# Per-batch slot schedule, reworked tail of the last batch's output projection, and final waits on the sync queue

A Trainium2 kernel in raw Bass, reviewed for correctness before it was run.

## The reference

~~~python
import numpy as np
import jax
import jax.numpy as jnp
def _softmax(x, axis=-1):
    return jax.nn.softmax(x, axis=axis)
def _gelu(x):
    return jax.nn.gelu(x, approximate=True)
def _silu(x):
    return jax.nn.silu(x)
def _sigmoid(x):
    return jax.nn.sigmoid(x)
def _layernorm(x, axis=-1, eps=1e-05):
    m = jnp.mean(x, axis=axis, keepdims=True)
    v = jnp.var(x, axis=axis, keepdims=True)
    return (x - m) / jnp.sqrt(v + eps)
def _scatter_add(tgt, idx, src, axis=0):
    return tgt.at[idx].add(src)
def _segment_sum(src, seg, n):
    return jax.ops.segment_sum(src, seg, n)
kernel_name = 'mk_prb_d1_jaxref_r8_34d001'
def setup_inputs(seed: int=0):
    np.random.seed(seed)
    _w = jnp.asarray
    def _L0_attn_setup():
        import jax, jax.numpy as jnp
        import numpy as np
        B, T, D = (1, 256, 512)
        H, G = (32, 8)
        HD = D // H
        REP = H // G
        KV_DIM = 2 * HD * G
        key = jax.random.key(seed)
        k0, k1, k2, k3 = jax.random.split(key, 4)
        x = jax.random.normal(k0, (B, T, D), dtype=jnp.float32)
        Wq = jax.random.normal(k1, (D, D), dtype=jnp.float32) * 0.02
        Wkv = jax.random.normal(k2, (D, KV_DIM), dtype=jnp.float32) * 0.02
        Wo = jax.random.normal(k3, (D, D), dtype=jnp.float32) * 0.02
        bo = jnp.zeros((D,), dtype=jnp.float32)
        return {'x': x, 'Wq': Wq, 'Wkv': Wkv, 'Wo': Wo, 'bo': bo}
    _L0_attn_in = _L0_attn_setup()
    def _L0_ffn_setup():
        import jax, jax.numpy as jnp
        import numpy as np
        H = 512
        I = 256
        E = 16
        TOPK = 4
        SI = 256
        key = jax.random.key(seed)
        ks = jax.random.split(key, 9)
        s = 0.02
        return {'hidden_states': jax.random.normal(ks[0], (2, 256, H), dtype=jnp.float32), 'gate_w': jax.random.normal(ks[1], (E, H), dtype=jnp.float32) * s, 'bias': jnp.zeros((E,), dtype=jnp.float32), 'Wg': jax.random.normal(ks[2], (E, I, H), dtype=jnp.float32) * s, 'Wu': jax.random.normal(ks[3], (E, I, H), dtype=jnp.float32) * s, 'Wd': jax.random.normal(ks[4], (E, H, I), dtype=jnp.float32) * s, 'Sg': jax.random.normal(ks[5], (SI, H), dtype=jnp.float32) * s, 'Su': jax.random.normal(ks[6], (SI, H), dtype=jnp.float32) * s, 'Sd': jax.random.normal(ks[7], (H, SI), dtype=jnp.float32) * s}
    _L0_ffn_in = _L0_ffn_setup()
    _d = {'L0_attn_x': _L0_attn_in['x'], 'L0_attn_Wq': _L0_attn_in['Wq'], 'L0_attn_Wkv': _L0_attn_in['Wkv'], 'L0_attn_Wo': _L0_attn_in['Wo'], 'L0_attn_bo': _L0_attn_in['bo'], 'L0_ffn_gate_w': _L0_ffn_in['gate_w'], 'L0_ffn_bias': _L0_ffn_in['bias'], 'L0_ffn_Wg': _L0_ffn_in['Wg'], 'L0_ffn_Wu': _L0_ffn_in['Wu'], 'L0_ffn_Wd': _L0_ffn_in['Wd'], 'L0_ffn_Sg': _L0_ffn_in['Sg'], 'L0_ffn_Su': _L0_ffn_in['Su'], 'L0_ffn_Sd': _L0_ffn_in['Sd']}
    _x0 = _d['L0_attn_x']
    _d['L0_attn_x'] = jax.random.normal(jax.random.fold_in(jax.random.key(seed), 1), (4, 256, 512), dtype=_x0.dtype)
    del _x0
    return _d
def reference(L0_attn_x, L0_attn_Wq, L0_attn_Wkv, L0_attn_Wo, L0_attn_bo, L0_ffn_gate_w, L0_ffn_bias, L0_ffn_Wg, L0_ffn_Wu, L0_ffn_Wd, L0_ffn_Sg, L0_ffn_Su, L0_ffn_Sd):
    def _L0_attn_ref(x, Wq, Wkv, Wo, bo):
        import jax, jax.numpy as jnp
        import numpy as np
        B, T, D = (1, 256, 512)
        H, G = (32, 8)
        HD = D // H
        REP = H // G
        KV_DIM = 2 * HD * G
        b, t, d = x.shape
        q = jnp.dot(x, Wq).reshape(b, t, H, HD).transpose(0, 2, 1, 3)
        kv = jnp.dot(x, Wkv).reshape(b, t, G, 2, HD).transpose(2, 3, 0, 1, 4)
        k, v = (kv[:, 0], kv[:, 1])
        k = jnp.broadcast_to(k[:, :, None], (G, b, REP, t, HD)).reshape(b, H, t, HD)
        v = jnp.broadcast_to(v[:, :, None], (G, b, REP, t, HD)).reshape(b, H, t, HD)
        scores = jnp.einsum('bhqd,bhkd->bhqk', q, k)
        causal = jnp.triu(jnp.ones((t, t), dtype=bool), 1)
        scores = jnp.where(causal[None, None], -jnp.inf, scores)
        weights = jax.nn.softmax(scores * (1.0 / HD ** 0.5), axis=-1)
        ctx = jnp.einsum('bhqk,bhkd->bhqd', weights, v)
        ctx = ctx.transpose(0, 2, 1, 3).reshape(b, t, d)
        return jnp.dot(ctx, Wo) + bo
    def _L0_ffn_ref(hidden_states, gate_w, bias, Wg, Wu, Wd, Sg, Su, Sd):
        import jax, jax.numpy as jnp
        import numpy as np
        H = 512
        I = 256
        E = 16
        TOPK = 4
        SI = 256
        orig_shape = hidden_states.shape
        x = hidden_states.reshape(-1, orig_shape[-1])
        scores = jax.nn.sigmoid(x @ gate_w.T) + bias
        topk_w, topk_idx = jax.lax.top_k(scores, TOPK)
        topk_w = topk_w / (jnp.sum(topk_w, axis=-1, keepdims=True) + 1e-20)
        cw = jnp.sum(jax.nn.one_hot(topk_idx, E, dtype=x.dtype) * topk_w[..., None], axis=1)
        g = jnp.einsum('th,eih->eti', x, Wg)
        u = jnp.einsum('th,eih->eti', x, Wu)
        z = jax.nn.silu(g) * u
        zw = z * cw.T[:, :, None]
        out = jnp.einsum('eti,ehi->th', zw, Wd)
        out = out + jax.nn.silu(x @ Sg.T) * (x @ Su.T) @ Sd.T
        return out.reshape(orig_shape)
    x = L0_attn_x
    xn = _layernorm(x, axis=-1)
    x = x + _L0_attn_ref(xn, L0_attn_Wq, L0_attn_Wkv, L0_attn_Wo, L0_attn_bo) + _L0_ffn_ref(xn, L0_ffn_gate_w, L0_ffn_bias, L0_ffn_Wg, L0_ffn_Wu, L0_ffn_Wd, L0_ffn_Sg, L0_ffn_Su, L0_ffn_Sd)
    return x
_drawn_inputs = setup_inputs
def setup_inputs(seed=0):
    import zlib
    import numpy as np
    out = dict(_drawn_inputs(seed))
    spreads = {'L0_attn_bo': (0.0, 0.1), 'L0_ffn_bias': (0.0, 0.53)}
    factors = {'L0_attn_Wq': 8.0,
     'L0_ffn_gate_w': 4.329,
     'L0_ffn_Wg': 3.313,
     'L0_ffn_Wu': 3.262,
     'L0_ffn_Wd': 3.241}
    for name, (base, spread) in spreads.items():
        noise = np.random.default_rng([zlib.crc32(name.encode()), seed]).standard_normal(out[name].shape)
        drawn = base * np.exp(spread * noise) if base else spread * noise
        out[name] = jnp.asarray(drawn.astype(out[name].dtype))
    for name, factor in factors.items():
        out[name] = (out[name] * factor).astype(out[name].dtype)
    return out
~~~

## The kernel before

This version passed the check below.

Parts that the change does not touch are left out, as marked.

~~~python
from contextlib import ExitStack
import concourse.bass as bass
from concourse import mybir
F32 = mybir.dt.float32
F32R = mybir.dt.float32r
BF16 = mybir.dt.bfloat16
F16 = mybir.dt.float16
I32 = mybir.dt.int32
ALU = mybir.AluOpType
ACT = mybir.ActivationFunctionType
AX = mybir.AxisListType
P = 128
B, T, D = 4, 256, 512
NTOK = B * T
NT = NTOK // P
KD = D // P
H, G = 32, 8
HD = D // H
REP = H // G
QT = T // P
NE, TOPK, FI = 16, 4, 256
FK = FI // P
NSLOT = (TOPK * NTOK + (NE - TOPK) + NE * (P - 1)) // P
BESIDE = ((0, 1), (2,), (3,), (4, 5), (6,), (7, 8), (9,), (10, 11))
SPS = sum(len(s) for s in BESIDE)
assert B * SPS == NSLOT + 1 and SPS % 2 == 0
NCOL = 1 + NSLOT
WCOLS = KD * 2 * FI + FK * D
GUC = KD * 2 * FI
PARTS = (slice(0, GUC), slice(GUC, WCOLS))
HALVES = (slice(0, GUC // 2), slice(GUC // 2, GUC))
STEPS = HALVES + PARTS[1:]
VG = G * HD + NE
TERMS = ((0, 0), (1, 0), (2, 0), (0, 1), (1, 1), (0, 2))
QROWS = len(TERMS) * HD
MROWS = 2
VCOL = 3 * HD + 1
QF = H * HD // P
UNITS = 2 + 2 * B
EARLY = 4
WARM = 18
MAXIMA_AT = {2: 0, 3: 1, 4: 2, 5: 3}
SHARED = 1
SCALE = HD ** -0.5
BIG = 1.0e30
EPS = 1e-5
# ... lines 47 to 54 left out
def block_program(nc, x, wqk, wvg, wo, bo, ebias, wexp, out):
    xn_rows = nc.dram_tensor("xn_rows", [NTOK + P, D], F32, kind="Internal").ap()
    q_parts = nc.dram_tensor("q_parts", [B, HD, 3, H, T], BF16, kind="Internal").ap()
    k_parts = nc.dram_tensor("k_parts", [HD, 3, G, NTOK], BF16, kind="Internal").ap()
    ctx = ExitStack()
    with ctx:
        def sb(name, shape, dt):
            return ctx.enter_context(nc.sbuf_tensor(name, shape, dt))
        def sem(name):
            return ctx.enter_context(nc.semaphore(name))
# ... lines 65 to 68 left out
        with nc.sbuf_tensor("wqk_sb", [P, KD, (H + G) * HD], F32) as wqk_sb:
# ... lines 70 to 158 left out
        psum = ctx.enter_context(nc.psum_tensor("psum", [P, 8, 512], F32))
        def bank(i, cols=512):
            return psum[:, i, 0:cols]
        def sems(names):
# ... lines 163 to 183 left out
        xg_in = [sem(f"xg_in{i}") for i in range(3)]
        y_out = [sem(f"y_out{i}") for i in range(2)]
        xn_stored = [sem(f"xn_stored{i}") for i in range(2)]
        parts_out = [sem(f"parts_out{i}") for i in range(2)]
        packed = [sem(f"packed{i}") for i in range(2)]
        packed_next, ones_next, z_out = sem("packed_next"), sem("ones_next"), sem("z_out")
        def arrivals(e):
            return e // 2 + 1 + e % 2
        PACK = 6 * 16
        def unit_parts(u):
            return slice(2 * (u % 2), 2 * (u % 2) + 2)
        def units_out(u):
            return 32 + 32 * (u // 2)
        def unit_bank(u):
            return min(u, 3) if u != EARLY else 0
        GU, XT, DN, PV = 5, 6, 7, 4
        GUB = (GU, 3)
        ZB, NM = 3, 2
        WO = (PV, 2)
        TRB = (0, 1, GU, XT)
        block = ctx.enter_context(nc.Block())
        HALF = (range(0, NT // 2), range(NT // 2, NT))
        def col(c, h):
            return sm[:, c, HALF[h].start:HALF[h].stop]
        def beside_down(b, g, j):
            return j == BESIDE[g][0] and len(BESIDE[g]) == 2 and g % 4 != 3 and not (b and j == 0)
        def pack_half(eng, half, b):
            heads = slice(H // 2 * half, H // 2 * (half + 1))
            groups = slice(G // 2 * half, G // 2 * (half + 1))
            for part, (first, terms) in enumerate(((0, 3), (3, 2), (5, 1))):
                rows = slice(HD * first, HD * (first + terms))
                eng.dma_start(q_pack[rows, heads, :].rearrange("r h t -> r (h t)"),
                              q_parts[b, :, 0:terms, heads, :].rearrange("r c h t -> r c (h t)")).then_inc(packed[half], 16)
                eng.dma_start(k_pack[rows, groups, :].rearrange("r c t -> r (c t)"),
                              k_parts[:, part, 2 * b + half, :].rearrange("r (a n) -> r a n", a=1)
                              .broadcast_to([HD, terms, NTOK])).then_inc(packed[half], 16)
        def pack_one(eng, i, b):
            part, first, terms = ((0, 0, 3), (1, 3, 2), (2, 5, 1))[i // 2]
            rows = slice(HD * first, HD * (first + terms))
            if i % 2 == 0:
                eng.dma_start(q_packs[b % 2][rows].rearrange("r h t -> r (h t)"),
                              q_parts[b, :, 0:terms, :, :].rearrange("r c h t -> r c (h t)")).then_inc(packed_next, 16)
            else:
                eng.dma_start(k_packs[b % 2][rows].rearrange("r c t -> r (c t)"),
                              k_parts[:, part, 2 * b:2 * b + 2, :].rearrange("r (c a) n -> r c (a n)", c=1)
                              .broadcast_to([HD, terms, 2 * NTOK])).then_inc(packed_next, 16)
        def q_rows(b, f):
            return q_parts[b, :, :, P // HD * f:P // HD * (f + 1), :].rearrange("r c h t -> h r c t")
        @block.sync
        def _(sp):
# ... lines 234 to 267 left out
            for t in range(NT):
# ... lines 269 to 277 left out
                if t == 3:
                    sp.wait_ge(ws_low, len(STEPS))
                    for part, cols in enumerate(PARTS):
                        sp.dma_start(wraw[:, 1, cols], wexp[1, :, cols]).then_inc(we_in[part][1], 16)
# ... lines 282 to 294 left out
            for e in range(2, NE):
# ... lines 296 to 299 left out
                if e == 3:
                    sp.wait_ge(table_ps, 2)
                    sp.dma_start(wo_sb[:, :, :], wo).then_inc(wo_in, 16)
                if e > 2:
                    announce(1, e - 2)
                announce(0, e)
                if e == 2:
                    for i in range(3, 6):
                        pack_one(sp, i, 1)
                if e > 2:
                    load(1, e - 1)
            announce(1, NE - 2)
            load(1, NE - 1)
            announce(1, NE - 1)
        @block.gpsimd
        def _(pool):
            own = Steps(pool, pool_step)
            pool.sem_inc(exp_done, 1)
            own.did(nc.gpsimd.memset(ident[:, :], 0.0))
            own.wait()
            own.did(nc.gpsimd.affine_select(out=ident[:, :], in_=ident[:, :], compare_op=ALU.not_equal, fill=1.0, base=0,
                                            pattern=[[-1, P]], channel_multiplier=1))
            own.wait()
            pool.sem_inc(const_ready, 1)
            own.did(nc.gpsimd.memset(ident_b[:, :], 0.0))
            own.did(nc.gpsimd.memset(mask_b[:, :], 0.0))
            own.did(nc.gpsimd.memset(before_b[:, :], 1.0))
# ... lines 327 to 347 left out
            pool.sem_inc(const_ready, 1)
            pool.wait_ge(small_in, 32)
            half_rows = NTOK + P // 2
            pool.dma_start(out[NTOK:half_rows, :], bo_sb[0:P // 2, :]).then_inc(y_out[0], 16)
            pool.dma_start(out[half_rows:NTOK + P, :], bo_sb[P // 2:P, :]).then_inc(y_out[1], 16)
            pool.dma_start(xn_rows[NTOK:NTOK + P, :], bo_sb[:, :]).then_inc(att_out, 16)
            def third_part(u):
                pool.wait_ge(mid_done, u + 1)
                nc.gpsimd.tensor_tensor(parts[:, 2, unit_parts(u), :].rearrange("p f t -> p (f t)"), rest[u % 2],
                                        parts[:, 1, unit_parts(u), :].rearrange("p f t -> p (f t)"),
# ... lines 358 to 360 left out
            for k in range(TOPK):
                if k % 2 == 0:
                    third_part(EARLY + k // 2)
                pool.wait_ge(cols_set, k + 1)
                for c in range(2):
                    nc.gpsimd.tensor_tensor(col_token[:, k, :, c], at_col[:, k],
# ... lines 367 to 374 left out
            def value_rest(c):
                pool.wait_ge(v_high, c + 1)
                pool.wait_ge(v_rest, c)
                nc.gpsimd.tensor_tensor(val, val, val_part[c], ALU.subtract).then_inc(v_rest, 1)
            for u in range(EARLY + 3, UNITS):
                third_part(u)
                if u < UNITS - 1:
                    value_rest(u - EARLY - 3)
            pool.wait_ge(att_out, 16)
            pool.wait_ge(gates_set, 3 * TOPK)
            pool.wait_ge(tab_ready, 1)
            for each in xn_stored:
                pool.wait_ge(each, 8 * NT)
            def rows_of(s):
                return bass.IndirectOffsetOnAxis(ap=tab[:, s + 1, 0:1].bitcast(I32), axis=0)
            def gather(s):
                if s >= 3:
                    pool.wait_ge(xt_ps, s - 2)
                nc.gpsimd.indirect_dma_start(out=rows_in[s % 3], out_offset=None, in_=xn_rows,
                                             in_offset=rows_of(s)).then_inc(xg_in[s % 3], 16)
            def add_rows(s):
                par = s % 2
                pool.wait_ge(y_sb, s + 2)
                pool.wait_ge(y_out[1 - par], 16 + (16 * ((s - 1) // 2 + 1) if s else 0))
                if s > SPS and s % SPS in (1, 2):
                    pool.wait_ge(att_out, 32 * (s // SPS) + (0 if s % SPS == 1 else 16))
                nc.gpsimd.indirect_dma_start(out=out, out_offset=rows_of(s), in_=rows_out[s % 3], in_offset=None,
                                             compute_op=ALU.add).then_inc(y_out[par], 16)
            def add_attention(b, qt):
                pool.wait_ge(att_sb, QT * b + qt + 2)
                newest = SPS * (b + 1) + qt if b < B - 1 else NSLOT - 1
                pool.wait_ge(y_out[newest % 2], 16 + 16 * (newest // 2 + 1))
                pool.dma_start(out[T * b + P * qt:T * b + P * (qt + 1), :], att[:, qt, :], accum_op=ALU.add).then_inc(att_out, 16)
            def sequence(b, last):
                for g in range(G):
                    for j in BESIDE[g]:
                        if SPS * b + j + 4 < NSLOT:
                            gather(SPS * b + j + 4)
                        if b and j in (3, 4):
                            add_attention(b - 1, j - 3)
                        s = SPS * b + j
                        if s >= 2:
                            add_rows(s - 2)
                if last:
                    add_rows(NSLOT - 1)
                    for qt in range(QT):
                        add_attention(b, qt)
            pool.wait_ge(proj_ps, UNITS)
            pool.wait_ge(lo_done, UNITS)
            nc.gpsimd.memset(k_packs[1][QROWS:P], 1.0).then_inc(ones_next, 1)
            for s in range(4):
                gather(s)
            pool.wait_ge(ones_next, 1)
            pool.wait_ge(att_out, 16)
            for each in stored:
                pool.wait_ge(each, 8 * NT)
            for b in range(B):
                sequence(b, b == B - 1)
            pool.wait_ge(att_out, 16 * QT * B + 16)
        @block.scalar
        def _(act):
            S = nc.scalar.activation
            act.sem_inc(y_sb, 1)
            act.sem_inc(w_high[0], 1)
            def square_root(h):
                act.wait_ge(sqrt_in, h + 1)
                S(col(1, h), col(0, h), ACT.Sqrt).then_inc(sqrt_done, 1)
            square_root(0)
            def xs_high_part(n):
                act.wait_ge(xnT_sb, n + 1)
                S(xgT[:, n % 2, 0, :, :], xT[:, :, n * P:(n + 1) * P], ACT.Copy).then_inc(xs_high, 1)
            def ws_high_part(i):
                act.wait_ge(we_in[i // 2][1], 16)
                S(wsplit[:, SHARED, 0, STEPS[i]], wraw[:, 1, STEPS[i]], ACT.Copy).then_inc(ws_high, 1)
            for t in range(NT + 1):
                if t < NT:
                    act.wait_ge(xnT_ps, t + 1)
                    S(xT[:, :, t * P:(t + 1) * P], bank(TRB[t % 4]).rearrange("p (k n) -> p k n", k=KD),
                      ACT.Copy).then_inc(xnT_sb, 1)
                if t:
                    act.wait_ge(vg_ps, t)
                    S(vg_sb[:, t - 1, :], bank(2 + (t - 1) % 2, VG), ACT.Copy).then_inc(vg_done, 1)
                if t == 2:
                    square_root(1)
# ... lines 459 to 469 left out
            def high_part(u):
# ... lines 471 to 473 left out
                S(parts[:, 0, unit_parts(u), :], bank(unit_bank(u)).rearrange("p (f t) -> p f t", f=2),
                  ACT.Copy).then_inc(hi_done, 1)
            def middle_part(u):
                act.wait_ge(rem_done, u + 1)
                S(parts[:, 1, unit_parts(u), :], rest[u % 2].rearrange("p (f t) -> p f t", f=2),
                  ACT.Copy).then_inc(mid_done, 1)
            ws_high_part(1)
            ws_high_part(2)
# ... lines 482 to 484 left out
            def tanh(n, par):
                act.wait_ge(gu_ps, n + 1)
                if n >= 2:
                    act.wait_ge(z_done, n - 1)
                S(th[:, par, :], bank(GUB[par] if n >= NT else GU, FI), ACT.Tanh, scale=0.5).then_inc(th_done, 1)
            def z_high(n, par, source=ZB):
                act.wait_ge(zt_ps, n + 1)
                S(zT[:, par, 0, :, :], bank(source, FI).rearrange("p (k n) -> p k n", k=FK),
                  ACT.Copy).then_inc(zt_high, 1)
            def z_rows(s):
                par = s % 2
                act.wait_ge(zt_ps, NT + s + 1)
                if s >= 2:
                    act.wait_ge(zt_sb, NT + s - 1)
                S(zf[:, par, :, :], bank(GUB[par], FI).rearrange("p (k n) -> p k n", k=FK), ACT.Copy).then_inc(z_out, 1)
                act.wait_ge(z_out, s + 1)
                S(zT[:, par, 0, :, :], zf[:, par, :, :], ACT.Copy).then_inc(zt_high, 1)
            def x_high(s, par):
                act.wait_ge(xt_ps, s + 1)
                S(xgT[:, par, 0, :, :], bank(XT).rearrange("p (k n) -> p k n", k=KD), ACT.Copy).then_inc(xt_high, 1)
            def weights_high(place, number, cols, part):
                act.wait_ge(w_ready[part], number)
                S(wsplit[:, place, 0, cols], wraw[:, place, cols], ACT.Copy).then_inc(w_high[part], 1)
            def first_in(s):
                return act.value_load(where[0:1, 2, s + 1:s + 2], min_val=0, max_val=NE)
# ... lines 510 to 519 left out
            def y_evac(s):
                par = s % 2
                act.wait_ge(dn_ps, NT + s + 1)
                if s >= 3:
                    act.wait_ge(y_out[1 - par], 16 + 16 * ((s - 3) // 2 + 1))
                S(rows_out[s % 3], bank(DN), ACT.Copy, scale=tab[:, s + 1, 1:2]).then_inc(y_sb, 1)
            def minus_maxima(idx, half):
                act.wait_ge(nmT_ps, idx + 1)
                S(negmT[:, :], psum[0:MROWS * QT * H // 2, NM, 0:P], ACT.Copy).then_inc(nmT_sb, 1)
                act.wait_ge(nmT_sb, idx + 1)
                act.dma_start(q_packs[idx // 2 % 2][QROWS:QROWS + MROWS, H // 2 * half:H // 2 * (half + 1), :]
                              .rearrange("p h (q c) -> p (h q) c", q=QT),
                              negmT[:, :]).then_inc(nm_in, 16)
            def value_part(c):
                if c:
                    act.wait_ge(v_rest, c)
                S(val_part[c], val, ACT.Copy).then_inc(v_high if c < 2 else v_ready, 1)
            for n in range(NT):
                if n:
# ... lines 539 to 559 left out
                act.wait_ge(each, 8 * NT)
            for i in range(2):
                act.wait_ge(parts_out[i], units_out(UNITS - 2 + i))
            def numerators(b, g):
                act.wait_ge(st_ps, G * b + g + 1)
                act.wait_ge(lo16_done, G * b + g + 1)
                S(pexp[:, g % 2, :], psum[:, 0:3, :].rearrange("p a n -> p (a n)"), ACT.Exp,
                  scale=SCALE).then_inc(exp_done, 1)
            def high16(b, g):
                act.wait_ge(exp_done, G * b + g + 2)
                act.wait_ge(pv_ps, G * b + g + 1)
                S(phi[:, g % 2, :], pexp[:, g % 2, :], ACT.Copy).then_inc(hi16_done, 1)
            def context_evac(b, qt, source):
                    act.wait_ge(ct_ps, QT * b + qt + 1)
                    S(ctxT[:, qt, :, :], bank(source).rearrange("p (k n) -> p k n", k=KD), ACT.Copy).then_inc(ct_sb, 1)
            def sequence(b, last, ahead):
                for g in range(G):
                    for j in BESIDE[g]:
                        s, par = SPS * b + j, j % 2
                        here, number = ahead
                        if j == BESIDE[g][0]:
                            numerators(b, g)
                        if j == BESIDE[g][-1] and (g == 3 or g == 7 and not last):
                            minus_maxima(2 * b + (g // 4 + 1), 1 - g // 4)
                        if s + 1 < NSLOT:
                            x_high(s + 1, 1 - par)
                        if s + 1 < NSLOT:
                            gate_up_high(number)
                        if s < NSLOT:
                            tanh(NT + s, par)
                        ahead = number, first_in(s + 2) if s + 2 < NSLOT else None
                        down_first = beside_down(b, g, j)
                        if s >= 2 and down_first:
                            y_evac(s - 2)
                        if s:
                            z_rows(s - 1)
                        if b and j == 0:
                            context_evac(b - 1, 0, PV)
                        if s >= 2 and not down_first:
                            y_evac(s - 2)
                        if b and j == 0:
                            context_evac(b - 1, 1, PV)
                        if j == BESIDE[g][0]:
                            high16(b, g)
                        if 0 < s < NSLOT:
                            down_high(here)
                        if 0 < b < B - 1 and j < 6:
                            pack_one(act, j, b + 1)
                if last:
                    y_evac(NSLOT - 1)
                    for qt in range(QT):
                        context_evac(b, qt, qt)
                return ahead
            ahead = None, first_in(1)
            for b in range(B):
                ahead = sequence(b, b == B - 1, ahead)
        @block.vector
        def _(dve):
            own = Steps(dve, dve_step)
            V = nc.vector
            def op(ins):
                own.did(ins)
                own.wait()
            dve.sem_inc(lo16_done, 2)
# ... lines 624 to 775 left out
            def slot_gates():
                dve.wait_ge(table_ps, 2)
                op(V.tensor_copy(tab_f[:, 1, :], psum[:, PV, 2 * NCOL:3 * NCOL]))
                op(V.tensor_tensor(tab_f[:, 2, :], tab_f[:, 1, :], psum[:, PV, 3 * NCOL:4 * NCOL], ALU.add))
                V.tensor_tensor(tab[:, :, 1], tab_f[:, 2, :], psum[:, PV, 4 * NCOL:5 * NCOL], ALU.add).then_inc(tab_ready, 1)
            def slot_experts():
                by_slot = [P, NCOL, NE]
# ... lines 783 to 792 left out
            def shared_out(n):
                dve.wait_ge(dn_ps, n + 1)
                dve.wait_ge(base_in[n % 2], 16 * (n // 2 + 1))
                if n >= 2:
                    dve.wait_ge(stored[n % 2], 16 * (n // 2))
                V.tensor_tensor(ysb[:, n % 2, :], base[:, n % 2, :], bank(DN), ALU.add).then_inc(shared_done, 1)
            def z_low(n, par, source=ZB):
                dve.wait_ge(zt_high, n + 1)
                V.tensor_tensor(zT[:, par, 1, :, :], bank(source, FI).rearrange("p (k n) -> p k n", k=FK),
# ... lines 802 to 807 left out
            def maxima(m, g):
                for qt in range(QT):
                    dve.wait_ge(max_ps, QT * m + qt + 1)
                    s_ = (psum[:, 1:3, :] if qt else psum[:, 0:1, :]).rearrange("p a (r n) -> p (a r) n", n=(qt + 1) * P)
                    V.tensor_reduce(negm[:, g // 4, 0, REP * (g % 4):REP * (g % 4) + REP, qt], s_, AX.X, ALU.max,
                                    negate=True).then_inc(negm_done, 1)
                if g % 4 == 3:
                    dve.wait_ge(negm_done, QT * (m + 1))
# ... lines 816 to 866 left out
            def low16(b, g):
                dve.wait_ge(hi16_done, G * b + g + 1)
                V.tensor_tensor(plo[:, g % 2, :], pexp[:, g % 2, :], phi[:, g % 2, :], ALU.subtract).then_inc(lo16_done, 1)
            def context(b, g):
                i = G * b + g
                dve.wait_ge(pv_ps, i + 3)
                sums = bank(PV, QT * REP * VCOL).rearrange("p (c n) -> p c n", c=QT * REP)
                own.did(V.reciprocal(den[:, :], sums[:, :, VCOL - 1]))
                V.tensor_reduce(csum[:, :, :], sums[:, :, 0:3 * HD].rearrange("p c (j d) -> p c d j", j=3), AX.X,
# ... lines 876 to 878 left out
                V.tensor_tensor(ctxs[:, :, g * REP * HD:(g + 1) * REP * HD].rearrange("p a (r d) -> p a r d", r=REP),
                                csum[:, :, :].rearrange("p (a r) d -> p a r d", a=QT),
                                den[:, :].rearrange("p (a r c) -> p a r c", a=QT, c=1).broadcast_to([P, QT, REP, HD]),
                                ALU.mult).then_inc(ctx_done, 1)
                dve.wait_ge(ctx_done, i + 1)
            def attention_out(b, qt, source):
                dve.wait_ge(wo_ps, QT * b + qt + 1)
                if qt == 0:
                    dve.wait_ge(att_out, 16 * QT * b + 16)
                V.tensor_tensor(att[:, qt, :], bank(source), bo_sb[:, :], ALU.add).then_inc(att_sb, 1)
            def sequence(b, last, ahead):
                for g in range(G):
                    for j in BESIDE[g]:
                        s, first = SPS * b + j, j == BESIDE[g][0]
                        before, here, number = ahead
                        if s + 1 < NSLOT:
                            x_low(s + 1, 1 - j % 2)
                        if b and j == 2:
                            attention_out(b - 1, 1, PV)
                        if not first and g:
                            context(b, g - 1)
                        with_maxima = first and not (last and g >= 4)
                        if with_maxima and g % 4 == 3:
                            maxima(G * b + (g + 4), (g + 4) % G)
                        if s + 1 < NSLOT:
                            gate_up_low(number)
                        if with_maxima and g % 4 != 3 and not beside_down(b, g, j):
                            maxima(G * b + (g + 4), (g + 4) % G)
                        if s < NSLOT:
                            gated(NT + s, j % 2)
                        if s:
                            z_rest(s - 1)
                        if 1 < s <= NSLOT:
                            down_low_of(before)
                        if with_maxima and beside_down(b, g, j):
                            maxima(G * b + (g + 4), (g + 4) % G)
                        if b and j == 1:
                            attention_out(b - 1, 0, PV)
                        ahead = here, number, first_in(s + 2) if s + 2 < NSLOT else None
                        if first:
                            if g and len(BESIDE[g]) == 1:
                                context(b, g - 1)
                            low16(b, g)
                context(b, G - 1)
                if last:
                    for qt in range(QT):
                        attention_out(b, qt, WO[qt])
                return ahead
            dve.wait_ge(slots_known, 1)
            down_low(0, 1)
            ahead = None, None, first_in(1)
            for b in range(B):
                ahead = sequence(b, b == B - 1, ahead)
        @block.tensor
        def _(pe):
            MM, TR = nc.tensor.matmul, nc.tensor.transpose
# ... lines 935 to 937 left out
            for i in range(WARM):
                TR(bank(DN, P), ident[:, :], ident[:, :])
            for t in range(NT + 1):
                if t < NT:
# ... lines 942 to 1000 left out
            def gate_up(par, place):
                split_product(bank(GU), lambda a, k: xgT[:, par, a, k, :], place, 0, KD).then_inc(gu_ps, 1)
            def slot_gate_up(s, place, number):
                pe.wait_ge(w_low[0], 2 * number)
                pe.wait_ge(xt_sb, s + 1)
                if s >= 2:
                    pe.wait_ge(z_out, s - 1)
                split_product(bank(GUB[s % 2]), lambda a, k: xgT[:, s % 2, a, k, :], place, 0, KD).then_inc(gu_ps, 1)
            def slot_down(s, place, number):
                pe.wait_ge(w_low[1], number)
                if s:
                    pe.wait_ge(y_sb, s + 1)
                down(NT + s, s % 2, place)
            def z_transpose(n, par, to=ZB):
                pe.wait_ge(z_done, n + 1)
                for k in range(FK):
                    last = TR(psum[:, to, k * P:(k + 1) * P], zz[:, par, k * P:(k + 1) * P], ident[:, :])
                last.then_inc(zt_ps, 1)
            def down(n, par, place):
                pe.wait_ge(zt_sb, n + 1)
                split_product(bank(DN), lambda a, k: zT[:, par, a, k, :], place, GUC, FK).then_inc(dn_ps, 1)
            def scores_for_max(b, m, g):
                for qt in range(QT):
# ... lines 1024 to 1033 left out
                    last.then_inc(max_ps, 1)
            def maxima_transpose(steps, half, to=NM):
                pe.wait_ge(negm_split, steps // 4)
                TR(psum[0:MROWS * QT * H // 2, to, 0:P], negm[:, half].rearrange("p c h q -> p (c h q)"),
# ... lines 1038 to 1046 left out
            for n in range(NT):
# ... lines 1048 to 1051 left out
                if EARLY + n < UNITS:
                    pe.wait_ge(rem_done, 1 if n == 0 else EARLY + n - (n == 1))
                    project(EARLY + n)
                if n in MAXIMA_AT:
# ... lines 1056 to 1095 left out
            def scores(b, g, max_steps):
                h0 = REP * g
                pe.wait_ge(exp_done, G * b + g + 1)
                pe.wait_ge(negm_done, 2 * max_steps)
                if g % 4 == 0:
# ... lines 1101 to 1107 left out
                for pr in range(2):
                    MM(psum[:, pr, :].rearrange("p (h t) -> p h t", h=2)[:, :, 0:P], mask_b[:, :],
                       ident_b[:, :].rearrange("p (a n) -> p a n", a=1).broadcast_to([P, 2, P]),
                       start=False, stop=True, skip_group_check=True)
                MM(psum[:, 2, :].rearrange("p (h t) -> p h t", h=REP), mask_b[:, :],
                   ident_b[:, :].rearrange("p (a n) -> p a n", a=1).broadcast_to([P, REP, P]),
                   start=False, stop=True, skip_group_check=True).then_inc(st_ps, 1)
            def weighted(b, g):
                i = G * b + g
                pe.wait_ge(lo16_done, i + 3)
                pe.wait_ge(csum_done, i + 1)
                for qt in range(QT):
                    for r in range(REP):
                        c = (qt * REP + r) * VCOL
                        parts = [(p_, kt) for kt in range(qt + 1) for p_ in (phi, plo)]
                        for m, (p_, kt) in enumerate(parts):
                            col = r * T + qt * P if kt == 0 else 2 * 512 + r * P
                            last = MM(psum[:, PV, c:c + VCOL], p_[:, g % 2, col:col + P],
                                      v_pack[:, QT * (g % B) + kt, 2 * b + g // B, 0:VCOL],
                                      start=m == 0, stop=m == len(parts) - 1, skip_group_check=True)
                last.then_inc(pv_ps, 1)
            def context_transpose(b, qt, to):
                for k in range(KD):
                    last = TR(psum[:, to, k * P:(k + 1) * P], ctxs[:, qt, k * P:(k + 1) * P], ident[:, :])
                last.then_inc(ct_ps, 1)
            def project_out(b, qt, to):
                for k in range(KD):
                    last = MM(bank(to), ctxT[:, qt, k, :], wo_sb[:, k, :], start=k == 0, stop=k == KD - 1)
                last.then_inc(wo_ps, 1)
            def output_projection(b):
                pe.wait_ge(ctx_done, G * (b + 1))
                pe.wait_ge(exp_done, G * (b + 1) + 1)
                for qt in range(QT):
                    context_transpose(b, qt, qt)
                for qt in range(QT):
                    pe.wait_ge(ct_sb, QT * b + qt + 1)
                    project_out(b, qt, WO[qt])
            pe.wait_ge(v_ready, 1)
            pe.wait_ge(shared_done, NT)
            def sequence(b, last, expert):
                s0 = SPS * b
                for g in range(G):
                    for j in BESIDE[g]:
                        s, first, par = s0 + j, j == BESIDE[g][0], j % 2
                        if first:
                            scores(b, g, G * b + (min(g + 4, G) if last else g + 4))
                        if j == BESIDE[g][-1] and (g == 3 or g == 7 and not last):
                            maxima_transpose(G * b + (g + 5), 1 - g // 4)
                        if s + 1 < NSLOT:
                            rows_transpose(s + 1)
                        if s < NSLOT:
                            slot_gate_up(s, *expert[s])
                        down_first = beside_down(b, g, j)
                        if s + 1 < NSLOT:
                            expert[s + 1] = expert_of(s + 1)
                        if s >= 2 and down_first:
                            slot_down(s - 2, *expert.pop(s - 2))
                        if s:
                            z_transpose(NT + s - 1, 1 - par, GUB[1 - par])
                        if first and not (last and g >= 4):
                            pe.wait_ge(exp_done, G * b + g + 2)
                            if b == 0 and g == 0:
                                pe.wait_ge(packed[1], PACK)
                            if g == 4:
                                pe.wait_ge(packed_next, PACK * (b + 1))
                            if b == 0 and g == 4:
                                pe.wait_ge(ones_next, 1)
                            scores_for_max(b, G * b + (g + 4), (g + 4) % G)
                        if b and j == 0:
                            pe.wait_ge(ctx_done, G * b)
                            context_transpose(b - 1, 0, PV)
                        if b and j == 1:
                            if b == 1:
                                pe.wait_ge(wo_in, 16)
                            pe.wait_ge(ct_sb, QT * b)
                            project_out(b - 1, 0, PV)
                        if s >= 2 and not down_first:
                            slot_down(s - 2, *expert.pop(s - 2))
                        if b and j == 0:
                            pe.wait_ge(ct_sb, QT * (b - 1) + 1)
                            context_transpose(b - 1, 1, PV)
                        if b and j == 1:
                            pe.wait_ge(att_sb, QT * (b - 1) + 2)
                            project_out(b - 1, 1, PV)
                        if first:
                            if g == 1:
                                pe.wait_ge(att_sb, QT * b + 1)
                            if g:
                                weighted(b, g - 1)
                        elif g == G - 1:
                            weighted(b, g)
                if last:
                    slot_down(NSLOT - 1, *expert.pop(NSLOT - 1))
                if last:
                    output_projection(b)
            for b in range(B):
                sequence(b, b == B - 1, expert)
def kernel(**inputs):
    import concourse.bacc as bacc
    import numpy as np
    from concourse.bass_utils import run_bass_kernel_spmd
    a = {name: np.asarray(v) for name, v in inputs.items()}
    def by_rows(w):
        return w.reshape(-1, P, w.shape[-1]).transpose(1, 0, 2)
    kv = a["L0_attn_Wkv"].reshape(D, G, 2, HD)
    wk, wv = kv[:, :, 0].reshape(D, G * HD), kv[:, :, 1].reshape(D, G * HD)
    gate = np.concatenate([a["L0_ffn_Wg"], a["L0_ffn_Sg"][None]])
    up = np.concatenate([a["L0_ffn_Wu"], a["L0_ffn_Su"][None]])
    down = np.concatenate([a["L0_ffn_Wd"], a["L0_ffn_Sd"][None]])
    gu = np.concatenate([gate.transpose(0, 2, 1), up.transpose(0, 2, 1)], axis=2)
    gu = gu.reshape(NE + 1, KD, P, 2 * FI).transpose(0, 2, 1, 3).reshape(NE + 1, P, GUC)
    dn = down.transpose(0, 2, 1).reshape(NE + 1, FK, P, D).transpose(0, 2, 1, 3).reshape(NE + 1, P, FK * D)
    laid = {
# ... lines 1221 to 1230 left out
    args = [nc.dram_tensor(name, v.shape, mybir.dt.from_np(v.dtype), kind="ExternalInput").ap() for name, v in laid.items()]
    out = nc.dram_tensor("out", (NTOK + P, D), F32, kind="ExternalOutput").ap()
# ... lines 1233 to 1236 left out
~~~

## The change

The change replaces the single `BESIDE` table with one per batch, so batch 0 carries 14 expert slots beside its attention groups, the middle batches 12 and the last batch 10. It shortens the tail. The last batch transposes and projects the first three 128-column chunks of its context early, while the final expert slot still runs, and leaves only the last chunk for after group 7. The vector engine's `context` step moves behind `gated` in two-slot groups, the closing wait on `att_out` moves to the sync queue, and closing waits on `y_out` are added there.

~~~diff
--- before.py
+++ after.py
@@ -20,11 +20,14 @@
 QT = T // P
 NE, TOPK, FI = 16, 4, 256
 FK = FI // P
 NSLOT = (TOPK * NTOK + (NE - TOPK) + NE * (P - 1)) // P
-BESIDE = ((0, 1), (2,), (3,), (4, 5), (6,), (7, 8), (9,), (10, 11))
-SPS = sum(len(s) for s in BESIDE)
-assert B * SPS == NSLOT + 1 and SPS % 2 == 0
+MIDDLE = ((0, 1), (2,), (3,), (4, 5), (6,), (7, 8), (9,), (10, 11))
+BESIDE = (((0, 1), (2, 3), (4,), (5, 6), (7, 8), (9, 10), (11,), (12, 13)), MIDDLE, MIDDLE,
+          ((0, 1), (2, 3), (4,), (5,), (6,), (7,), (8,), (9,)))
+SLOTS = [sum(len(s) for s in beside) for beside in BESIDE]
+START = [sum(SLOTS[:b]) for b in range(B)]
+assert sum(SLOTS) == NSLOT + 1 and all(n % 2 == 0 for n in SLOTS)
 NCOL = 1 + NSLOT
 WCOLS = KD * 2 * FI + FK * D
 GUC = KD * 2 * FI
 PARTS = (slice(0, GUC), slice(GUC, WCOLS))
@@ -198,16 +201,17 @@
             return min(u, 3) if u != EARLY else 0
         GU, XT, DN, PV = 5, 6, 7, 4
         GUB = (GU, 3)
         ZB, NM = 3, 2
-        WO = (PV, 2)
+        WO = (2, 3)
+        EARLY_K, LATE_K = range(KD - 1), range(KD - 1, KD)
         TRB = (0, 1, GU, XT)
         block = ctx.enter_context(nc.Block())
         HALF = (range(0, NT // 2), range(NT // 2, NT))
         def col(c, h):
             return sm[:, c, HALF[h].start:HALF[h].stop]
         def beside_down(b, g, j):
-            return j == BESIDE[g][0] and len(BESIDE[g]) == 2 and g % 4 != 3 and not (b and j == 0)
+            return j == BESIDE[b][g][0] and len(BESIDE[b][g]) == 2 and g % 4 != 3 and not (b and j == 0)
         def pack_half(eng, half, b):
             heads = slice(H // 2 * half, H // 2 * (half + 1))
             groups = slice(G // 2 * half, G // 2 * (half + 1))
             for part, (first, terms) in enumerate(((0, 3), (3, 2), (5, 1))):
@@ -310,8 +314,12 @@
                     load(1, e - 1)
             announce(1, NE - 2)
             load(1, NE - 1)
             announce(1, NE - 1)
+            for par in range(2):
+                newest = NSLOT - 1 - (NSLOT - 1 - par) % 2
+                sp.wait_ge(y_out[par], 16 + 16 * (newest // 2 + 1))
+            sp.wait_ge(att_out, 16 * QT * B + 16)
         @block.gpsimd
         def _(pool):
             own = Steps(pool, pool_step)
             pool.sem_inc(exp_done, 1)
@@ -395,25 +403,26 @@
             def add_rows(s):
                 par = s % 2
                 pool.wait_ge(y_sb, s + 2)
                 pool.wait_ge(y_out[1 - par], 16 + (16 * ((s - 1) // 2 + 1) if s else 0))
-                if s > SPS and s % SPS in (1, 2):
-                    pool.wait_ge(att_out, 32 * (s // SPS) + (0 if s % SPS == 1 else 16))
+                b = sum(s >= first for first in START) - 1
+                if b and s - START[b] in (1, 2):
+                    pool.wait_ge(att_out, 32 * b + 16 * (s - START[b] - 1))
                 nc.gpsimd.indirect_dma_start(out=out, out_offset=rows_of(s), in_=rows_out[s % 3], in_offset=None,
                                              compute_op=ALU.add).then_inc(y_out[par], 16)
             def add_attention(b, qt):
                 pool.wait_ge(att_sb, QT * b + qt + 2)
-                newest = SPS * (b + 1) + qt if b < B - 1 else NSLOT - 1
+                newest = START[b + 1] + qt if b < B - 1 else NSLOT - 1
                 pool.wait_ge(y_out[newest % 2], 16 + 16 * (newest // 2 + 1))
                 pool.dma_start(out[T * b + P * qt:T * b + P * (qt + 1), :], att[:, qt, :], accum_op=ALU.add).then_inc(att_out, 16)
             def sequence(b, last):
                 for g in range(G):
-                    for j in BESIDE[g]:
-                        if SPS * b + j + 4 < NSLOT:
-                            gather(SPS * b + j + 4)
+                    for j in BESIDE[b][g]:
+                        if START[b] + j + 4 < NSLOT:
+                            gather(START[b] + j + 4)
                         if b and j in (3, 4):
                             add_attention(b - 1, j - 3)
-                        s = SPS * b + j
+                        s = START[b] + j
                         if s >= 2:
                             add_rows(s - 2)
                 if last:
                     add_rows(NSLOT - 1)
@@ -429,9 +438,8 @@
             for each in stored:
                 pool.wait_ge(each, 8 * NT)
             for b in range(B):
                 sequence(b, b == B - 1)
-            pool.wait_ge(att_out, 16 * QT * B + 16)
         @block.scalar
         def _(act):
             S = nc.scalar.activation
             act.sem_inc(y_sb, 1)
@@ -568,19 +576,20 @@
             def high16(b, g):
                 act.wait_ge(exp_done, G * b + g + 2)
                 act.wait_ge(pv_ps, G * b + g + 1)
                 S(phi[:, g % 2, :], pexp[:, g % 2, :], ACT.Copy).then_inc(hi16_done, 1)
-            def context_evac(b, qt, source):
-                    act.wait_ge(ct_ps, QT * b + qt + 1)
-                    S(ctxT[:, qt, :, :], bank(source).rearrange("p (k n) -> p k n", k=KD), ACT.Copy).then_inc(ct_sb, 1)
+            def context_evac(b, qt, source, chunks=slice(0, KD), late=0):
+                act.wait_ge(ct_ps, QT * (b + late) + qt + 1)
+                S(ctxT[:, qt, chunks, :], bank(source).rearrange("p (k n) -> p k n", k=KD)[:, chunks, :],
+                  ACT.Copy).then_inc(ct_sb, 1)
             def sequence(b, last, ahead):
                 for g in range(G):
-                    for j in BESIDE[g]:
-                        s, par = SPS * b + j, j % 2
+                    for j in BESIDE[b][g]:
+                        s, par = START[b] + j, j % 2
                         here, number = ahead
-                        if j == BESIDE[g][0]:
+                        if j == BESIDE[b][g][0]:
                             numerators(b, g)
-                        if j == BESIDE[g][-1] and (g == 3 or g == 7 and not last):
+                        if j == BESIDE[b][g][-1] and (g == 3 or g == 7 and not last):
                             minus_maxima(2 * b + (g // 4 + 1), 1 - g // 4)
                         if s + 1 < NSLOT:
                             x_high(s + 1, 1 - par)
                         if s + 1 < NSLOT:
@@ -598,18 +607,21 @@
                         if s >= 2 and not down_first:
                             y_evac(s - 2)
                         if b and j == 0:
                             context_evac(b - 1, 1, PV)
-                        if j == BESIDE[g][0]:
+                        if last and g == G - 1:
+                            for qt in range(QT):
+                                context_evac(b, qt, qt, slice(0, KD - 1))
+                        if j == BESIDE[b][g][0]:
                             high16(b, g)
                         if 0 < s < NSLOT:
                             down_high(here)
                         if 0 < b < B - 1 and j < 6:
                             pack_one(act, j, b + 1)
                 if last:
                     y_evac(NSLOT - 1)
                     for qt in range(QT):
-                        context_evac(b, qt, qt)
+                        context_evac(b, qt, qt, slice(KD - 1, KD), 1)
                 return ahead
             ahead = None, first_in(1)
             for b in range(B):
                 ahead = sequence(b, b == B - 1, ahead)
@@ -887,17 +899,15 @@
                     dve.wait_ge(att_out, 16 * QT * b + 16)
                 V.tensor_tensor(att[:, qt, :], bank(source), bo_sb[:, :], ALU.add).then_inc(att_sb, 1)
             def sequence(b, last, ahead):
                 for g in range(G):
-                    for j in BESIDE[g]:
-                        s, first = SPS * b + j, j == BESIDE[g][0]
+                    for j in BESIDE[b][g]:
+                        s, first = START[b] + j, j == BESIDE[b][g][0]
                         before, here, number = ahead
                         if s + 1 < NSLOT:
                             x_low(s + 1, 1 - j % 2)
                         if b and j == 2:
                             attention_out(b - 1, 1, PV)
-                        if not first and g:
-                            context(b, g - 1)
                         with_maxima = first and not (last and g >= 4)
                         if with_maxima and g % 4 == 3:
                             maxima(G * b + (g + 4), (g + 4) % G)
                         if s + 1 < NSLOT:
@@ -905,8 +915,10 @@
                         if with_maxima and g % 4 != 3 and not beside_down(b, g, j):
                             maxima(G * b + (g + 4), (g + 4) % G)
                         if s < NSLOT:
                             gated(NT + s, j % 2)
+                        if not first and g:
+                            context(b, g - 1)
                         if s:
                             z_rest(s - 1)
                         if 1 < s <= NSLOT:
                             down_low_of(before)
@@ -915,9 +927,9 @@
                         if b and j == 1:
                             attention_out(b - 1, 0, PV)
                         ahead = here, number, first_in(s + 2) if s + 2 < NSLOT else None
                         if first:
-                            if g and len(BESIDE[g]) == 1:
+                            if g and len(BESIDE[b][g]) == 1:
                                 context(b, g - 1)
                             low16(b, g)
                 context(b, G - 1)
                 if last:
@@ -1125,34 +1137,27 @@
                             last = MM(psum[:, PV, c:c + VCOL], p_[:, g % 2, col:col + P],
                                       v_pack[:, QT * (g % B) + kt, 2 * b + g // B, 0:VCOL],
                                       start=m == 0, stop=m == len(parts) - 1, skip_group_check=True)
                 last.then_inc(pv_ps, 1)
-            def context_transpose(b, qt, to):
-                for k in range(KD):
+            def context_transpose(b, qt, to, chunks=range(KD)):
+                for k in chunks:
                     last = TR(psum[:, to, k * P:(k + 1) * P], ctxs[:, qt, k * P:(k + 1) * P], ident[:, :])
                 last.then_inc(ct_ps, 1)
-            def project_out(b, qt, to):
-                for k in range(KD):
-                    last = MM(bank(to), ctxT[:, qt, k, :], wo_sb[:, k, :], start=k == 0, stop=k == KD - 1)
-                last.then_inc(wo_ps, 1)
-            def output_projection(b):
-                pe.wait_ge(ctx_done, G * (b + 1))
-                pe.wait_ge(exp_done, G * (b + 1) + 1)
-                for qt in range(QT):
-                    context_transpose(b, qt, qt)
-                for qt in range(QT):
-                    pe.wait_ge(ct_sb, QT * b + qt + 1)
-                    project_out(b, qt, WO[qt])
+            def project_out(b, qt, to, chunks=range(KD)):
+                for k in chunks:
+                    last = MM(bank(to), ctxT[:, qt, k, :], wo_sb[:, k, :], start=k == 0, stop=k == KD - 1, skip_group_check=True)
+                if KD - 1 in chunks:
+                    last.then_inc(wo_ps, 1)
             pe.wait_ge(v_ready, 1)
             pe.wait_ge(shared_done, NT)
             def sequence(b, last, expert):
-                s0 = SPS * b
+                s0 = START[b]
                 for g in range(G):
-                    for j in BESIDE[g]:
-                        s, first, par = s0 + j, j == BESIDE[g][0], j % 2
+                    for j in BESIDE[b][g]:
+                        s, first, par = s0 + j, j == BESIDE[b][g][0], j % 2
                         if first:
                             scores(b, g, G * b + (min(g + 4, G) if last else g + 4))
-                        if j == BESIDE[g][-1] and (g == 3 or g == 7 and not last):
+                        if j == BESIDE[b][g][-1] and (g == 3 or g == 7 and not last):
                             maxima_transpose(G * b + (g + 5), 1 - g // 4)
                         if s + 1 < NSLOT:
                             rows_transpose(s + 1)
                         if s < NSLOT:
@@ -1196,11 +1201,23 @@
                                 weighted(b, g - 1)
                         elif g == G - 1:
                             weighted(b, g)
                 if last:
+                    pe.wait_ge(ctx_done, G * b + 6)
+                    pe.wait_ge(exp_done, G * (b + 1) + 1)
+                    for qt in range(QT):
+                        context_transpose(b, qt, qt, EARLY_K)
                     slot_down(NSLOT - 1, *expert.pop(NSLOT - 1))
-                if last:
-                    output_projection(b)
+                    for qt in range(QT):
+                        pe.wait_ge(ct_sb, QT * b + qt + 1)
+                        project_out(b, qt, WO[qt], EARLY_K)
+                    weighted(b, G - 1)
+                    pe.wait_ge(ctx_done, G * (b + 1))
+                    for qt in range(QT):
+                        context_transpose(b, qt, qt, LATE_K)
+                    for qt in range(QT):
+                        pe.wait_ge(ct_sb, QT * (b + 1) + qt + 1)
+                        project_out(b, qt, WO[qt], LATE_K)
             for b in range(B):
                 sequence(b, b == B - 1, expert)
 def kernel(**inputs):
     import concourse.bacc as bacc
~~~

## The check

The check is the build for the chip, then a run in the instruction-level simulator with its race detector on. The run must end, and the outputs must be finite and agree with the reference within bounds. The ways it can end:

A. it passes
B. a data race: two accesses to the same memory (SBUF, PSUM or DRAM) that nothing orders, a PSUM bank conflict among them
C. a semaphore race: a wait that different increments can meet, or an increment or clear that is not ordered with a wait and can change what the wait sees
D. deadlock or hang: instructions wait on each other for ever, whether the build finds the cycle, the simulator stops, or the run times out
E. NaN or inf turns up in an output or on the way
F. wrong values: finite, but they differ from the reference by more than the check allows
G. a read of memory that was never written or still holds another tile's data, or an access out of bounds
H. the build refuses the kernel: no space, an operand or instruction that the hardware rules do not allow, or a check of the builder such as low-precision accumulation
I. the chip stops the program with an error

## The review, before the run

**Table arithmetic.** `NSLOT` is 6140 // 128 = 47. The tables sum to 14 + 12 + 12 + 10 = 48 and `START` is 0, 14, 26, 38. Every start is even, so `j % 2` still equals `s % 2` for `GUB`, `zT` and `xgT`.

**Accumulation into `out`.** `add_rows` waits for `att_out` at 32b and 32b + 16 for offsets 1 and 2. With the initial 16, those values are batch b-1's two attention adds. Both are issued at j = 3 and 4, just ahead of the row adds that need them. `add_attention` waits on `START[b + 1] + qt`, which is the last row add issued before it. Safe.

**Final waits on sync.** Parity 0 has 24 row adds (16 + 384 = 400). Parity 1 has 23 (16 + 368 = 384). The formula gives both. Safe.

**`context` after `gated`.** `weighted(b, g - 1)` was issued in the group's first slot, and `slot_gate_up` needs nothing from `context`. For g = 7, `weighted(b, 7)` needs, of the `context` steps, only the preceding `context(b, 6)`. No cycle.

**New `beside_down` positions.** `slot_down(s - 2)` uses `zt_sb` and `w_low[1]` values produced one step earlier by `z_rest` and `down_low_of`. `y_evac` on the scalar engine takes the same branch. Safe.

**Tail banks.** The tail counts agree: `ct_ps` and `ct_sb` each gain two more increments, and the late waits use `QT * (b + 1) + qt + 1`. The early transposes take banks 0 and 1 after `exp_done` reaches 33. `WO` in banks 2 and 3 follows the last scores and the last z evacuation. Splitting an accumulation group around other matmuls is acceptable when nothing else writes that bank before the group ends.

**Maxima hand-off in groups of one slot.** This is the place that deserves the least trust. The tensor engine runs, in this order within one j:

- `if first: scores(...)`
- `if j == BESIDE[b][g][-1] and (g == 3 or g == 7 and not last): maxima_transpose(G * b + (g + 5), 1 - g // 4)`
- much later, `if first and not (last and g >= 4): ... scores_for_max(b, G * b + (g + 4), (g + 4) % G)`

With a pair, `scores_for_max` runs in the first j and the transpose in the second. The old table had pairs at g = 3 and g = 7. Batches 0 to 2 still do: (5,6), (12,13), and (4,5), (10,11).

The last batch's table gives g = 3 the single slot `(5,)`. There j = 5 is both first and last.

Take b = 3, g = 3, s = 43. `maxima_transpose(32, 1)` executes `pe.wait_ge(negm_split, steps // 4)`, a wait for 8. The vector engine splits when `g % 4 == 3`, at m = 3, 7, ..., 31, so the eighth split follows `maxima(31, 7)`. The split's increment is in omitted lines. One per split is the count that fits `steps // 4` in the version that passed.

`maxima(31, 7)` waits for `max_ps` 63 and 64. Those come from `scores_for_max` with m = 31, which sits below the blocked wait in the same in-order tensor queue. At that point `negm_split` is 7 and nothing else can raise it.

The preceding `scores` call agrees. It asks only for `negm_done` of 2 * 31, so m = 31 is not expected to be done yet.

A second cycle closes on the other engines:

- The scalar engine runs `minus_maxima(7, 1)` (waiting for `nmT_ps` 8) before `x_high(44)`.
- The vector engine runs `x_low(44)` before `maxima(31, 7)`.

The last batch's g = 7 is also single, but `not last` excludes it. No earlier point in batches 0 to 2 or in g = 0 to 2 of batch 3 breaks, so the stall comes first. The new tail is never reached.

Chances: A 3%, B 3%, C 1%, D 89%, E 0.5%, F 2%, G 0.5%, H 0.7%, I 0.3%.

Forecast: D

## The result

The version deadlocked.

~~~text
DeadlockException: Deadlock detected!
simulate(): machine quiescent with 13 timeline(s) still parked — deadlock:
  core 0 I-10262: parked on SemWait { wait: SyncWait { sync_type: semaphore, id: 125, ant_name: Some("xt_high"), wait_mode: sem_ge_imm, wait_value: Some(45), wait_reg: None }, receive_overhead_ns: 7 }
  core 0 I-10264: parked on DeviceAcquire { device: Engine { engine: DVE, component: WAIT_STAGE }, role: OTHER, parts: DeviceParts { mask: 65535, mode: 0 } }
  core 0 I-10266: parked on DeviceAcquire { device: Engine { engine: DVE, component: WAIT_STAGE }, role: OTHER, parts: DeviceParts { mask: 65535, mode: 0 } }
  core 0 I-10268: parked on DeviceAcquire { device: Engine { engine: DVE, component: WAIT_STAGE }, role: OTHER, parts: DeviceParts { mask: 65535, mode: 0 } }
  core 0 I-10270: parked on DeviceAcquire { device: Engine { engine: DVE, component: WAIT_STAGE }, role: OTHER, parts: DeviceParts { mask: 65535, mode: 0 } }
  core 0 I-10272: parked on DeviceAcquire { device: Engine { engine: DVE, component: WAIT_STAGE }, role: OTHER, parts: DeviceParts { mask: 65535, mode: 0 } }
  core 0 I-17681: parked on DeviceAcquire { device: Engine { engine: PE, component: WAIT_STAGE }, role: OTHER, parts: DeviceParts { mask: 65535, mode: 0 } }
  core 0 I-17681: parked on SemWait { wait: SyncWait { sync_type: semaphore, id: 154, ant_name: Some("negm_split"), wait_mode: sem_ge_imm, wait_value: Some(8), wait_reg: None }, receive_overhead_ns: 29 }
  core 0 I-17683: parked on DeviceAcquire { device: Engine { engine: PE, component: WAIT_STAGE }, role: OTHER, parts: DeviceParts { mask: 65535, mode: 0 } }
  core 0 I-287: parked on SemWait { wait: SyncWait { sync_type: semaphore, id: 189, ant_name: Some("y_out0"), wait_mode: sem_ge_imm, wait_value: Some(400), wait_reg: None }, receive_overhead_ns: 0 }
  core 0 I-4807: parked on SemWait { wait: SyncWait { sync_type: semaphore, id: 155, ant_name: Some("nmT_ps"), wait_mode: sem_ge_imm, wait_value: Some(8), wait_reg: None }, receive_overhead_ns: 8 }
  core 0 I-4809: parked on DeviceAcquire { device: Engine { engine: Activation, component: WAIT_STAGE }, role: OTHER, parts: DeviceParts { mask: 65535, mode: 0 } }
  core 0 I-801: parked on SemWait { wait: SyncWait { sync_type: semaphore, id: 134, ant_name: Some("y_sb"), wait_mode: sem_ge_imm, wait_value: Some(43), wait_reg: None }, receive_overhead_ns: 8 }
  Core 0: PE waits for DVE, DVE waits for ACT, ACT waits for PE.
  The program has branches, so an instruction said to be still to come may never run.
[cut]
~~~

## The repair

A later version passed the same check. Against the failing version:

~~~diff
--- before.py
+++ after.py
@@ -17,19 +17,19 @@
 H, G = 32, 8
 HD = D // H
 REP = H // G
 QT = T // P
 NE, TOPK, FI = 16, 4, 256
 FK = FI // P
 NSLOT = (TOPK * NTOK + (NE - TOPK) + NE * (P - 1)) // P
 MIDDLE = ((0, 1), (2,), (3,), (4, 5), (6,), (7, 8), (9,), (10, 11))
 BESIDE = (((0, 1), (2, 3), (4,), (5, 6), (7, 8), (9, 10), (11,), (12, 13)), MIDDLE, MIDDLE,
-          ((0, 1), (2, 3), (4,), (5,), (6,), (7,), (8,), (9,)))
+          ((0, 1), (2,), (3,), (4, 5), (6,), (7,), (8,), (9,)))
 SLOTS = [sum(len(s) for s in beside) for beside in BESIDE]
 START = [sum(SLOTS[:b]) for b in range(B)]
 assert sum(SLOTS) == NSLOT + 1 and all(n % 2 == 0 for n in SLOTS)
 NCOL = 1 + NSLOT
 WCOLS = KD * 2 * FI + FK * D
 GUC = KD * 2 * FI
 PARTS = (slice(0, GUC), slice(GUC, WCOLS))
 HALVES = (slice(0, GUC // 2), slice(GUC // 2, GUC))
 STEPS = HALVES + PARTS[1:]
~~~

## Why

**The lines.** The fault is the last batch's new table, `((0, 1), (2, 3), (4,), (5,), (6,), (7,), (8,), (9,))`. Group 3 has one slot, `(5,)`. The sequences of three engines assume that group 3 has two.

On the tensor engine the transpose of the maxima runs at the last slot of group 3: `if j == BESIDE[b][g][-1] and (g == 3 or g == 7 and not last)`. The scores it depends on run later in the body, at the first slot: `if first and not (last and g >= 4)`. With `(4, 5)`, the scores fall in trip j = 4 and the transpose in trip j = 5. With `(5,)`, both fall in one trip, with the transpose first.

**The trip.** `START[3]` is 38, so b = 3, g = 3, j = 5 is s = 43.

- **PE.** `maxima_transpose(32, 1)` comes before `rows_transpose(44)` and `scores_for_max(3, 31, 7)`. It waits for `negm_split` to reach 32 // 4 = 8. No other trip asks for 8; the call before it, at b = 2 and g = 7, asks for 28 // 4 = 7.
- **DVE.** `x_low(44)` comes before `maxima(31, 7)`, and the eighth split follows that `maxima`. The tool shows DVE parked on `xt_high` 45, which x block 44 would supply.
- **ACT.** `minus_maxima(7, 1)` comes before `x_high(44)`, the 45th increment of `xt_high`. It waits for `nmT_ps` 8, which follows PE's transpose.

So PE waits for a split behind DVE's `x_low(44)`. DVE waits for an increment behind ACT's `minus_maxima(7, 1)`. ACT waits for the transpose at which PE stands. This is the tool's line: "PE waits for DVE, DVE waits for ACT, ACT waits for PE."

The other parked waits follow from it. `y_sb` 43 is `add_rows(41)`, called at s = 43. Its `y_evac(41)` stands after `x_high(44)` in ACT's trip. `y_out0` 400 is the new closing wait on the sync queue, which cannot be met until all row adds end.

There is also a shorter cycle that DVE never reached. `maxima(31, 7)` needs `max_ps` 63 and 64, and these come from `scores_for_max` behind PE's blocked wait. By the code, releasing `xt_high` alone would not have let the run finish (not run).

**The repair.** One line changes, to `((0, 1), (2,), (3,), (4, 5), (6,), (7,), (8,), (9,))`. The pair moves from group 1 to group 3. The scores for m = 31 and `maxima(31, 7)` now fall in j = 4, and `maxima_transpose` and `minus_maxima` in j = 5. The table still has ten slots, so `START`, the slot parities and the assert are unchanged.

This restores the order, so it is a cure for this table. The sequences still carry the unstated rule that group 3, and group 7 of every batch but the last, must have at least two slots. The assert does not check that rule.

The repair leaves the new tail, `WO`, the move of `context`, the closing waits on the sync queue and batch 0's table as they were. The repaired version passed with all of them, so none of them caused this failure by itself.

**What is not settled.** The bodies of `x_low` and `rows_transpose`, and the line that raises `negm_split`, are left out above. The values 45 and 8 in the tool's list fit the reading given here. A repair that reorders the sequences instead of the table is not shown.

## On a chip

It would hang on a chip too. "Trainium Architecture — The Big Picture" in the Trainium skill gives each engine its own instruction stream, joined to the others only by semaphores, and "TensorE: Matmul & The Clock Gate" in the Trainium skill lets the tensor queue pull only weight loads ahead, so `scores_for_max` cannot overtake the blocked wait. "Debugging Trainium Hangs" in the Trainium skill names unsatisfiable semaphore waits as a cause of a hang; no chip run is shown.

## The review in hindsight

The review was right, in the letter and in the place. The deciding step was to put the conditions `j == BESIDE[b][g][-1]` and `first` beside each other in code order, and then look for a group where one j satisfies both. It found `(5,)` at group 3 of the last batch. It worked out s = 43, the wait for 8 on `negm_split`, and why group 7 of that batch is exempt.

It ranked the two cycles the other way round from the run. Its main account has PE against `maxima(31, 7)` on `max_ps`. In the run DVE stopped earlier, at `xt_high` 45, so the cycle printed by the tool is the one the review called the second. The review had the order needed to see this, since it notes that `x_low(44)` comes before `maxima(31, 7)`.

In its account of that second cycle it lists ACT and DVE but does not close the ring by saying that `nmT_ps` 8 comes from the same blocked PE transpose. The forecast does not depend on this.

It cleared `WO` without quoting the lines that order banks 2 and 3. The repaired version's pass agrees with that conclusion.

## What to carry to other kernels

When a schedule table is reshaped, find every test on the first or last entry of a group and ask what happens when one entry is both. Two steps that used to fall in successive trips then fall in one, in the order of the loop body, and a consumer's wait can land ahead of its producer in the same in-order queue. Do this for each engine's loop, since a ring can close through engines whose code the change hardly touched. An assert on totals and parity does not protect an ordering rule.
